# Two graph layers with relational messages, layer normalisation and a feed-forward block

A Trainium2 kernel in raw Bass, and a series of changes to it. Each change is traced through the code, then its result is given.

The kernel runs two graph layers over 1250 nodes held as ten blocks of 125 rows, and edges are sorted so that one-hot matmuls sum gathered table rows pair by pair. The vector engine adds each pair into `ACC0` or `ACC1` with `add_pair`, using block keys loaded into registers, and a slot is finished once its share of the `NP` pairs is in. The first layer's slots read and rewrite `XA`, while the second layer joins `ACC1` with the self term in `ACC0`, normalises into `xq`, runs a feed-forward block through `GP` and `perm_ps`, and adds the residual from `XA`. Each compute engine walks the same numbered steps in its own queue, and semaphores such as `tile_done`, `mm_free`, `w2_ready` and `dve_step` order the engines and the vector engine's own results. Matrix operands are kept as a high and a low fp16 part so that the products stay close to fp32.

## The inputs

The reference program's inputs, by name, type and shape:

~~~text
x: float32 [1250, 512]
src: int32 [21250]
dst: int32 [21250]
edge_type_4: int32 [21250]
L0_gnn_wc: float32 [512, 512]
L0_gnn_wn: float32 [512, 512]
L0_gnn_bias: float32 [512]
L1_gnn_self_W: float32 [512, 512]
L1_gnn_self_b: float32 [512]
L1_gnn_rel_W: float32 [4, 512, 512]
L1_gnn_rel_b: float32 [4, 512]
L1_gnn_ln1_w: float32 [512]
L1_gnn_ln1_b: float32 [512]
L1_gnn_W1: float32 [512, 1024]
L1_gnn_b1: float32 [1024]
L1_gnn_W2: float32 [1024, 512]
L1_gnn_b2: float32 [512]
L1_gnn_ln2_w: float32 [512]
L1_gnn_ln2_b: float32 [512]
~~~

## The kernel

This version passes the check below. Parts that the changes do not touch are left out, as marked.

~~~python
import concourse.bass as bass
from concourse import mybir
from contextlib import ExitStack
def build_gnn(nc, x, src, dst, etype, wc, wn, bias0, self_w, self_b, rel_w, rel_b, ln1_w, ln1_b, w1, b1, w2, b2,
              ln2_w, ln2_b, out):
    fp32, fp16, i32 = mybir.dt.float32, mybir.dt.float16, mybir.dt.int32
    ALU, ACT, AX = mybir.AluOpType, mybir.ActivationFunctionType, mybir.AxisListType
    N, D = x.shape
    E = src.shape[0]
    R = rel_w.shape[0]
    F = w1.shape[1]
    P = 128
    EPS = 1e-5
    BR = 125
    NB = N // BR
    KD, KF = D // P, F // P
    EP = 125
    EC = E // EP
    assert NB * BR == N and EP * EC == E and R == 4 and D == 512 and F == 1024
    MAGIC, SHIFT = 1049, 17
    assert all(v * MAGIC >> SHIFT == v // BR for v in range(N)) and N * MAGIC < 2 ** 24
    assert N <= 2047
    TYPE_AT = 8
    PAIR = 2 * P
    NP = (E + NB * (PAIR - 1)) // PAIR
    T = 2 * NP
    DONE = [NP * (j + 1) // NB for j in range(NB)]
    assert T % 8 == 0 and T % 4 == 0
    RING = 10
    BATCH = 8
    WIDE = 96
    assert NP <= WIDE and 4 * WIDE <= 512
    SORTS = -(-EC // BATCH)
    ONEHOTS = T // BATCH
    REP = 8
    BY_ACT = [[0 if n < 4 else 4 for n in range(SORTS)], [BATCH] * SORTS]
    ACT_PAID = [sum(1 for v in (BY_ACT[0] + BY_ACT[1])[:n] if v) for n in range(2 * SORTS + 1)]
    HS = 1024.0
    TO_TABLE = 2.0 ** -15
    WN, WC, REL, SELF, W1C, W2C, LNW, LNB = 0, 1, 2, 6, 7, 8, 9, 10
    NT = 11
    TR_IN = [3 + 4 * b // 3 for b in range(NB)]
    BETA_IN = [n + 3 for n in TR_IN]
    EARLY = 2
    ALPHA_IN = [b - EARLY for b in range(NB)]
    SCALE_B, SCALE_C = 15, 56
    SUM_LOADS = [0, 0, 1, 2]
    SUMS_A = [3, 5, 8, 10, 13]
    SUMS_C = [32, 37, 46, 50]
    RANK_B = [1, 2, 3, 4, 6, 7, 9, 11, 12]
    KEYS_B = [86, 88]
    SPLIT_B = [4, 9, 12, 14, 24]
    LOAD_B = [1, 3, 6, 8, 16]
    SELF_PLUS = 23
    RAWS = [0] * 5 + [0, 1, 2, 0, 0] + [0] * 8
    RAW_USE = [RAWS[:n].count(q) for n, q in enumerate(RAWS)]
    SORT_B = [16 + 3 * n for n in range(SORTS)]
    SORT_OF = {s: n for n, s in enumerate(SORT_B)}
    LISTS_C = NP + 1
    LAG = 2
    TRANS = 4
    LEAD = 4
    HALF = 7
    TAIL = 20
    def slots_at(step, after):
        return [j for j in range(NB) if DONE[j] + after == step]
    def halves_at(step):
        return [(j, h) for j in range(NB) for h in range(2 * R) if DONE[j] + HALF + h == step]
    def units_at(step):
        return [(j, m) for j in range(NB) for m in range(R) if DONE[j] + HALF + 2 * m + 2 == step]
    GROUPS = [[0, 1], [2, 3], [4, 5], [6], [7], [8], [9]]
    BASE = [DONE[g[-1]] for g in GROUPS]
    GROUP_OF = {j: (g, a) for g, slots in enumerate(GROUPS) for a, j in enumerate(slots)}
    RATE = [1] * (len(GROUPS) - 2) + [2, 2]
    def w1_at(step):
        return [(g, f) for g in range(len(GROUPS)) for f in range(KF)
                if BASE[g] + HALF + f // RATE[g] == step]
    def w2_at(step):
        return [(j, f) for g, slots in enumerate(GROUPS) for a, j in enumerate(slots) for f in range(KF)
                if BASE[g] + HALF + KF // RATE[g] + 2 + (a * (KF + 2) + f) // 2 == step]
    def out_at(step):
        return [j for j, f in w2_at(step - 1) if f == KF - 1]
    def last_at(step):
        return out_at(step - 1 - LAG)
    W2_ORDER = [j for s in range(NP + 40) for j, f in w2_at(s) if f == KF - 1]
    W1_ORDER = [u for s in range(NP + 40) for u in w1_at(s)]
    W1_AT = {u: n for n, u in enumerate(W1_ORDER)}
    W2_AT = {j: n for n, j in enumerate(W2_ORDER)}
    assert W2_ORDER == list(range(NB))
    SPLIT_C = [2, 6, 10, 14]
    NORM_AT = {("h1", j): j for j in range(NB)}
    for s in range(NP + 40):
        for j in slots_at(s, -1):
            NORM_AT["x1", j] = len(NORM_AT)
        for j in out_at(s):
            NORM_AT["y", j] = len(NORM_AT)
    TRU = {"rank0": 0, "scale_a": 1, "scale_b": 2, "rank1": 3}
    for s in range(NP + TAIL):
        if s == SCALE_C:
            TRU["scale_c"] = len(TRU)
        for j in slots_at(s, TRANS):
            TRU["h1", j] = len(TRU)
    for j in range(NB):
        TRU["x1", j] = len(TRU)
    MMU_A, MMU_B, MMU_S, MMU_C = NB, 2 * NB, 2 * NB + NB * R, 2 * NB + NB * (R + 1)
    AHEAD = 3
    SELF_IN = [j - AHEAD for j in range(NB)]
    beta_table = nc.dram_tensor("beta_table", [N, 2 * D], fp16, kind="Internal").ap()
    message_table = nc.dram_tensor("message_table", [N, R * 2 * D], fp16, kind="Internal").ap()
    tables = [beta_table, message_table.rearrange("n (r d) -> (n r) d", r=R)]
    ctx = ExitStack()
    with ctx:
        def sb(name, shape, dt=fp32):
            return ctx.enter_context(nc.sbuf_tensor(name, shape, dt))
        def ps(name, shape, dt=fp32):
            return ctx.enter_context(nc.psum_tensor(name, shape, dt))
        def sem(name):
            return ctx.enter_context(nc.semaphore(name))
        def words(shape, dt):
            n = 1
            for size in shape[1:]:
                n *= size
            return -(-(n * (2 if dt == fp16 else 4)) // 32) * 8
        def zone(name, *uses):
            got, most = [], 0
            for use in uses:
                with ExitStack() as stack:
                    got += [stack.enter_context(nc.sbuf_tensor(n, s, d)) for n, s, d in use]
# ... lines 129 to 131 left out
        CW = D + 2
        XA = sb("XA", [P, NB, D])
        def rank_scratch(l):
            return [(f"mask{l}", [EP, NB, EC], fp16), (f"seen{l}", [EP, NB, EC], fp16),
                    (f"place{l}", [EP, NB, EC], fp32), ("reach0", [1, NP, NB], fp16)]
# ... lines 137 to 139 left out
        ACC = [ACC0, ACC1]
        def h1T(j, part):
            return ACC0[:, j, :].bitcast(fp16)[:, part * KD * BR:(part + 1) * KD * BR]
        REL_W, wn_raw, wc_raw, WN_P, p2_rep, W1_P, W2_P = zone(
            "zone_weights", [("REL_W", [P, R, 2, KD, D], fp16)],
            [("wn_raw", [P, KD, D], fp32), ("wc_raw", [P, KD, D], fp32), ("WN_P", [P, 2, KD, D], fp16),
             ("p2_rep", [EP, EC, REP], fp16)],
            [("W1_P", [P, 2, KD, F], fp16), ("W2_P", [P, 2, KF, D], fp16)])
        SELF_W, beta_out, bias_raw, xq = zone("zone_self", [("SELF_W", [P, 2, KD, D], fp16)],
                                    [("beta_out", [P, 3, 2 * D], fp16), ("bias_raw", [R + 2, D], fp32)], [("xq", [P, 4, D], fp32)])
        raws = [sb("raw", [P, KD * D]), raw1, raw2]
        h0T, msg_out, GP, gl = zone("zone_h0T", [("h0T", [P, 2, NB, KD * BR], fp16)],
                                    [("msg_out", [P, 2, R, 2 * D], fp16)],
                                    [("GP", [P, 2, 2, KF, 2 * BR], fp16), ("gl", [P, 4, 2 * BR], fp32)])
        WC_P, h1, xT = zone("zone_h1", [("WC_P", [P, 2, KD, D], fp16)],
                                 [("h1", [P, 2, D], fp32)],
                                 [("xT", [P, 2, 2, KD, 2 * BR], fp16)])
        rows = sb("rows", [P, RING, 2 * D], fp16)
        onehot = sb("onehot", [P, 2, BATCH, P], fp16)
        plain, tileh, paid, LN1W, LN1B, LN2W, B2, LN2B, ob, mask1, seen1, place1, reach0 = zone(
            "zone_sort", [("plain", [P, 2, BATCH, PAIR], fp16), ("tileh", [P, BATCH, WIDE], fp16),
                          ("paid", [P, 2, BATCH, 2, WIDE], fp16)],
            [("LN1W", [P, D], fp32), ("LN1B", [P, D], fp32), ("LN2W", [P, D], fp32), ("B2", [P, D], fp32),
             ("LN2B", [P, D], fp32), ("ob", [P, 2, D], fp32)], rank_scratch(1))
        row_rep, tile_rep, p1_rep = (sb(n, [EP, EC, REP], fp16) for n in ("row_rep", "tile_rep", "p1_rep"))
        edges, pay_i, reach1 = zone("zone_edges", [("edges", [EP, 3, EC], i32)], [("pay_i", [P, 3, T], i32)],
# ... lines 166 to 174 left out
        BIAS = sb("BIAS", [P, D], fp16)
        SEL = sb("SEL", [P, R + 2, BR], fp16)
        b1_sb = sb("b1_sb", [P, KF])
        ln1_sb = sb("ln1_sb", [P, 2, KD])
        junk = sb("junk", [P, KF])
        b1_sum = sb("b1_sum", [P, 1])
        ident = sb("ident", [P, P])
# ... lines 182 to 205 left out
        S = s_i[:, 0, :].bitcast(fp32)
        RS = s_i[:, 1, :].bitcast(fp32)
        K = sb("K", [P, 14])
        K_WN, K_WC, K_SELF, K_REL, K_MSG, K_X, K_PRE, K_G, K_OUT, K_BIAS, K_MIN = 0, 1, 2, 3, 7, 8, 9, 10, 11, 12, 13
# ... lines 210 to 212 left out
        norms_sb = sb("norms_sb", [P, 4, 4])
        var, rstd, negmu, shift = (norms_sb[:, n, :] for n in range(4))
        minus_half = sb("minus_half", [P, 5])
        inv = sb("inv", [P, NB])
# ... lines 217 to 258 left out
        w2_ready, w2_free = sem("w2_ready"), sem("w2_free")
        y_ready = sem("y_ready")
        stored = [sem(f"stored{s}") for s in range(2)]
        block = ctx.enter_context(nc.Block())
        SPLITS = ((0, 112), (112, BR))
        XCUT = ((0, 5), (5, 10))
# ... lines 265 to 267 left out
        def _(sp):
# ... lines 269 to 273 left out
            for c, (a, b) in enumerate(XCUT):
                for lo, hi in SPLITS:
                    sp.dma_start(XA[lo:hi, a:b, :], xb[lo:hi, a:b, :]).then_inc(x_in[c], 16)
            sp.dma_start(wc_raw[:, :, :], wc.rearrange("(k p) n -> p k n", p=P)).then_inc(wc_in, 16)
            sp.dma_start(bias_raw[0:1, :], bias0.rearrange("(o n) -> o n", o=1)).then_inc(small_in, 16)
# ... lines 279 to 289 left out
            def load_raw(n):
                q = RAWS[n]
                if RAW_USE[n]:
                    sp.wait_ge(raw_free[q], RAW_USE[n])
                k, width = loads[n].shape[1:]
                sp.dma_start(raws[q][:, :].rearrange("p (k n) -> p k n", k=k), loads[n]).then_inc(raw_in[q], 16)
# ... lines 296 to 325 left out
            for j in range(NB):
                sp.wait_ge(keys_made, 2)
                at = sp.value_load(ids[0:1, 1, j:j + 1], min_val=0, max_val=NB - 1)
                sp.wait_ge(y_ready, j + 1)
                for lo, hi in SPLITS:
                    sp.dma_start(outb[lo:hi, bass.ds(at, 1), :], ob[lo:hi, j % 2, :].unsqueeze(1)
# ... lines 332 to 335 left out
        def _(pool):
            norms = [0]
            def inverse_std(s):
                norms[0] += 1
                pool.wait_ge(var_ready, norms[0])
                nc.gpsimd.tensor_tensor(rstd[0:BR, s:s + 1], var[0:BR, s:s + 1], minus_half[0:BR, 0:1], ALU.pow
                                        ).then_inc(rstd_made, 1)
# ... lines 343 to 358 left out
            for l in range(2):
                pool.wait_ge(lists_ready, l + 1)
                if l == 0:
                    for s in range(3):
                        pool.wait_ge(beta_stored[s], 32 * len(range(s, NB, 3)))
                else:
                    for s in range(2):
# ... lines 366 to 384 left out
        def _(act):
            steps = [0]
            def done(ins):
                ins.then_inc(act_step, 1)
                steps[0] += 1
                act.wait_ge(act_step, steps[0])
            def square_sum(of, to):
                return nc.scalar.activation(of, of, ACT.Square, accum_out=to)
# ... lines 393 to 401 left out
            def reps(l):
                act.wait_ge(reps_wanted, l + 1)
                nc.scalar.copy(p1_rep[:, :, :], p116[:, :].unsqueeze(2).to_broadcast([EP, EC, REP])
                               ).then_inc(reps_made, 1)
            def norm_sums(c):
                act.wait_ge(x_in[c], 32)
                for b in range(*XCUT[c]):
                    ins = nc.scalar.activation(H0[0:BR, b, :], XA[0:BR, b, :], ACT.Copy,
                                               accum_out=lnsum[0:BR, 0, b:b + 1])
                ins.then_inc(sums0, 1)
            def norm_squares(c):
                act.wait_ge(mean0, c + 1)
                for b in range(*XCUT[c]):
                    ins = nc.scalar.activation(H0[0:BR, b, :], XA[0:BR, b, :], ACT.Square,
                                               bias=lnsum[0:BR, 1, b:b + 1], accum_out=lnsum[0:BR, 2, b:b + 1])
                ins.then_inc(sums0, 1)
            def norm_relu(c):
                act.wait_ge(rstd0, c + 1)
                for b in range(*XCUT[c]):
                    nc.scalar.activation(H0[0:BR, b, :], XA[0:BR, b, :], ACT.Relu, scale=lnsum[0:BR, 3, b:b + 1],
                                         bias=lnsum[0:BR, 0, b:b + 1]).then_inc(h0_made, 1)
# ... lines 423 to 436 left out
            def h0T_split(b):
                act.wait_ge(h0T_ready, b + 1)
                nc.scalar.activation(h0T[:, 0, b, :], pair[b % 2][:, 0:KD * BR], ACT.Copy, scale=HS
                                     ).then_inc(h0T_high, 1)
            def beta_split(b):
                act.wait_ge(mm_ready, b + 1)
                if b >= 3:
                    act.wait_ge(beta_stored[b % 3], 32 * (b // 3))
                nc.scalar.activation(beta_out[0:BR, b % 3, 0:D], mm[b % 2][0:BR, :], ACT.Copy, scale=TO_TABLE
                                     ).then_inc(beta_high, 1)
            def raw_sum(n, to):
                q = RAWS[n]
                act.wait_ge(raw_in[q], 16 * (RAW_USE[n] + 1))
                square_sum(raws[q][:, :], to).then_inc(raw_free[q], 1)
# ... lines 451 to 480 left out
            def transposed(j):
                act.wait_ge(tr_ready, TRU["h1", j] + 1)
                act.wait_ge(x_kept, j + 1)
                nc.scalar.activation(h1T(j, 0), tr[:, 0:KD * BR], ACT.Copy, scale=HS).then_inc(hT_high, 1)
            for i in range(NP + TAIL):
                if i in SPLIT_B:
# ... lines 487 to 490 left out
                    if q == R:
                        act.wait_ge(self_plus, 1)
                        for s in range(3):
                            act.wait_ge(beta_stored[s], 32 * len(range(s, NB, 3)))
                    act.wait_ge(raw_in[RAWS[n]], 16 * (RAW_USE[n] + 1))
                    to = REL_W[:, q, 0] if q < R else SELF_W[:, 0]
# ... lines 497 to 533 left out
            def self_sum(j):
                u = MMU_S + j
                act.wait_ge(mm_ready, u + 1)
                nc.scalar.activation(ACC0[0:BR, j, 0:D], mm[u % 2][0:BR, :], ACT.Copy, scale=K[0:BR, K_SELF:K_SELF + 1]
                                     ).then_inc(self_made, 1)
                act.wait_ge(self_made, j + 1)
                act.sem_inc(mm_free, 1)
            for j in range(AHEAD):
                self_sum(j)
            for i in range(NP + 40):
# ... lines 544 to 563 left out
                for j in slots_at(i, TRANS + 1):
                    g, a = GROUP_OF[j]
                    act.wait_ge(tr_ready, TRU["x1", j] + 1)
                    if g >= 2 and a == 0:
                        act.wait_ge(mm_ready, MMU_C + W1_AT[g - 2, KF - 1] + 1)
                    nc.scalar.activation(xT[:, g % 2, 0, :, a * BR:(a + 1) * BR],
                                         tr[:, 0:KD * BR].rearrange("p (k n) -> p k n", k=KD), ACT.Copy,
                                         scale=K[:, K_X:K_X + 1]).then_inc(xT_high, 1)
                for g, f in w1_at(i - 1):
# ... lines 573 to 579 left out
                    if g >= 2 and f == 0:
                        act.wait_ge(w2_ready, GROUPS[g - 2][-1] + 1)
                    act.wait_ge(mm_free, MMU_C + u + 1)
                    nc.scalar.activation(GP[:, g % 2, 0, f, 0:nodes], gl[:, u % 4, 0:nodes], ACT.Copy,
                                         scale=K[:, K_G:K_G + 1]).then_inc(g_high, 1)
        @block.vector
        def _(dve):
            steps = [0]
            def mark(ins):
                ins.then_inc(dve_step, 1)
                steps[0] += 1
                return steps[0]
            def settle():
                dve.wait_ge(dve_step, steps[0])
            def done(ins):
                mark(ins)
                settle()
            V = nc.vector
# ... lines 598 to 618 left out
            def rank_scan(l):
                done(V.tensor_tensor_scan(seen[l][:, :, :].rearrange("p k j -> p (k j)"),
                                          ones16[0:EP, 0:1].to_broadcast([EP, NB * EC]),
                                          mask[l][:, :, :].rearrange("p k j -> p (k j)"), 0.0, ALU.mult, ALU.add))
                done(V.tensor_copy(last[:, 1:NB + 1], seen[l][:, :, EC - 1]))
                V.tensor_tensor(counts16[:, :], last[:, 1:NB + 1], last[:, 0:NB], ALU.subtract).then_inc(counts_made, 1)
# ... lines 625 to 642 left out
            def rank_places(l, ks):
                for k in ks:
                    mark(V.scalar_tensor_tensor(out=place[l][:, k, :], in0=seen[l][:, k, :],
                                                scalar=place_at[0:EP, l, k:k + 1], in1=mask[l][:, k, :], op0=ALU.add,
                                                op1=ALU.mult))
# ... lines 648 to 656 left out
            def rank_rows(l):
                mark(V.tensor_scalar(ib[:, :], ia[:, :], 8, None, ALU.logical_shift_right))
                done(V.tensor_scalar(ia[:, :], ia[:, :], PAIR - 1, None, ALU.bitwise_and))
                mark(V.tensor_copy(row_rep[:, :, :], ia[:, :].unsqueeze(2).to_broadcast([EP, EC, REP])))
            def rank_tiles(l):
                done(V.tensor_copy(tile_rep[:, :, :], ib[:, :].unsqueeze(2).to_broadcast([EP, EC, REP])))
# ... lines 663 to 682 left out
            def sort_onehots(l, n):
# ... lines 684 to 686 left out
                def wide(rep, width):
                    return rep[:, c, :].unsqueeze(2).to_broadcast([EP, cols, width // REP, REP])
                def numbers(width):
                    return iota16[0:EP, 0:width].rearrange("p (a r) -> p a r", r=REP).unsqueeze(1).to_broadcast(
                        [EP, cols, width // REP, REP])
                def made(t):
                    return t.rearrange("p c (a r) -> p c a r", r=REP)
# ... lines 694 to 710 left out
            def sorted_lists():
                by_pair = perm_ps[:, 0:4 * WIDE].rearrange("p (f h w) -> p h w f", f=2, h=2)
                return by_pair[:, 0, 0:NP, :], by_pair[:, 1, 0:NP, :]
            def pairs_of(tiles):
                return tiles.rearrange("p (w f) -> p w f", f=2)
            def lists(l):
# ... lines 717 to 721 left out
                else:
                    done(V.tensor_scalar(pairs_of(pay_i[:, 2, :]), p1, -1.0, 0.0, ALU.add, ALU.max))
                    mark(V.tensor_scalar(pay_i[:, 2, :], pay_i[:, 2, :], R, None, ALU.mult))
                    done(V.tensor_copy(pairs_of(pay_i[:, 0, :]), p2))
                    mark(V.tensor_scalar(pay_i[:, 1, :], pay_i[:, 0, :], TYPE_AT, None, ALU.logical_shift_right))
                    done(V.tensor_scalar(pay_i[:, 0, :], pay_i[:, 0, :], 2 ** TYPE_AT - 1, None, ALU.bitwise_and))
                    done(V.tensor_tensor(gidx[:, 1, :], pay_i[:, 2, :], pay_i[:, 1, :], ALU.add))
                    V.sem_inc(lists_ready, 1)
            def seg_reps(l):
                of = pairs_of(pay_i[:, 0, :]) if l else sorted_lists()[1]
                done(V.tensor_scalar(seg_rep[:, :, :].rearrange("p (w f) r -> p w f r", f=2),
                                     of.unsqueeze(3).to_broadcast([P, NP, 2, REP]), -1.0, None, ALU.add))
                V.sem_inc(perm_free, 1)
            def onehots(l, q):
                n = l * ONEHOTS + q
                if n >= 2:
                    dve.wait_ge(tile_done, BATCH * (n - 1))
                V.tensor_tensor(onehot[:, n % 2].rearrange("p c (a r) -> p c a r", r=REP),
                                iota16[:, 0:P].rearrange("p (a r) -> p a r", r=REP).unsqueeze(1).to_broadcast(
                                    [P, BATCH, P // REP, REP]),
                                seg_rep[:, q * BATCH:(q + 1) * BATCH, :].unsqueeze(2).to_broadcast(
                                    [P, BATCH, P // REP, REP]), ALU.is_equal).then_inc(onehot_made, 1)
            key_regs = [dve.alloc_register(f"key{u}") for u in range(4)]
            keys = [None] * 4
            def add_pair(l, i):
                if i % 4 == 0:
                    dve.load(key_regs, key_row[0:1, l, i:i + 4])
                    keys[:] = [dve.snap(r, min_val=0, max_val=NB - 1) for r in key_regs]
                n = l * NP + i
                dve.wait_ge(tile_done, 2 * (n + 1))
                dve.wait_ge(added, n)
                a = ACC[l][0:BR, bass.ds(keys[i % 4], 1), 0:D + 1]
                V.tensor_tensor(a, a, pair[n % 2][0:BR, 0:D + 1].unsqueeze(1), ALU.add).then_inc(added, 1)
            id_regs = [dve.alloc_register(f"id{u}") for u in range(2)]
            def block_id(row, j, u):
                dve.load(id_regs[u], ids[0:1, row, j:j + 1])
                return bass.ds(dve.snap(id_regs[u], min_val=0, max_val=NB - 1), 1)
            def moments(of, s):
                done(V.bn_stats(stats[0:BR, s, :], of))
                done(V.bn_aggr(mv[0:BR, s, :], stats[0:BR, s, :]))
                mark(V.tensor_scalar(negmu[0:BR, s:s + 1], mv[0:BR, s, 0:1], -1.0, None, ALU.mult))
                V.tensor_scalar(var[0:BR, s:s + 1], mv[0:BR, s, 1:2], EPS, None, ALU.add).then_inc(var_ready, 1)
            def scales(a, b, name):
# ... lines 765 to 771 left out
                done(V.tensor_scalar(t_q[:, w], t_f[:, w].bitcast(i32), 24, None, ALU.logical_shift_right))
                mark(V.tensor_scalar(s_e[:, 0, w], t_q[:, w], -1, 205, ALU.mult, ALU.add))
                done(V.tensor_scalar(s_e[:, 1, w], t_q[:, w], 49, None, ALU.add))
                done(V.tensor_scalar(s_i[:, :, w], s_e[:, :, w], 23, None, ALU.logical_shift_left))
            def const(k):
                return K[:, k:k + 1]
# ... lines 778 to 781 left out
            dve.wait_ge(consts, 2)
            mark(V.tensor_scalar(upper16[:, :], iota_f[:, :], index_p[:, 0:1], None, ALU.is_gt))
            mark(V.tensor_scalar(ident[:, :], iota_f[:, :], index_p[:, 0:1], None, ALU.is_equal))
            done(V.tensor_scalar(sel_at[:, 0:1], index_p[:, :], 32.0, -32.0, ALU.is_ge, ALU.mult))
            done(V.tensor_tensor(sel_at[:, 1:2], sel_at[:, 0:1], index_p[:, :], ALU.add))
            done(V.tensor_scalar(SEL[:, :, :], iota16[:, 0:R + 2].unsqueeze(2).to_broadcast([P, R + 2, BR]),
                                 sel_at[:, 1:2], HS, ALU.is_equal, ALU.mult))
            V.sem_inc(cleared, 1)
# ... lines 790 to 798 left out
            def mean_0(c):
                a, b = XCUT[c]
                dve.wait_ge(sums0, c + 1)
                V.tensor_scalar(lnsum[0:BR, 1, a:b], lnsum[0:BR, 0, a:b], -1.0 / D, None, ALU.mult).then_inc(mean0, 1)
            def var_0(c):
                a, b = XCUT[c]
                dve.wait_ge(sums0, c + 3)
                V.tensor_scalar(lnsum[0:BR, 2, a:b], lnsum[0:BR, 2, a:b], 1.0 / D, EPS, ALU.mult, ALU.add
                                ).then_inc(var0, 1)
            def shift_0(c):
                a, b = XCUT[c]
                dve.wait_ge(pow0, c + 1)
                V.tensor_tensor(lnsum[0:BR, 0, a:b], lnsum[0:BR, 1, a:b], lnsum[0:BR, 3, a:b], ALU.mult
                                ).then_inc(rstd0, 1)
# ... lines 813 to 817 left out
            def h0T_low_part(b):
                dve.wait_ge(h0T_high, b + 1)
                V.scalar_tensor_tensor(out=h0T[:, 1, b, :], in0=pair[b % 2][:, 0:KD * BR], scalar=HS,
                                       in1=h0T[:, 0, b, :], op0=ALU.mult, op1=ALU.subtract).then_inc(h0T_low, 1)
            def beta_low_part(b):
                dve.wait_ge(beta_high, b + 1)
                V.scalar_tensor_tensor(out=beta_out[0:BR, b % 3, D:2 * D], in0=mm[b % 2][0:BR, :], scalar=TO_TABLE,
                                       in1=beta_out[0:BR, b % 3, 0:D], op0=ALU.mult, op1=ALU.subtract
                                       ).then_inc(beta_low, 1)
            def weight_low(n, of, to, high, k):
                dve.wait_ge(w_high, n)
                return V.scalar_tensor_tensor(out=to, in0=of, scalar=S[0:to.shape[0], k:k + 1], in1=high, op0=ALU.mult,
                                              op1=ALU.subtract)
            for n in range(SORTS):
# ... lines 832 to 850 left out
                if n == SCALE_B + 3:
                    scales(WC, W1C, "scale_b")
                    mark(V.tensor_scalar(const(K_WC), RS[:, WC:WC + 1], 1.0 / HS, None, ALU.mult))
                    done(V.tensor_reduce(const(K_MIN), S[:, REL:SELF], AX.X, ALU.min))
                    mark(V.tensor_scalar(const(K_SELF), RS[:, SELF:SELF + 1], 1.0 / HS, None, ALU.mult))
                    mark(V.tensor_scalar(K[:, K_REL:K_REL + R], RS[:, REL:SELF], const(K_MIN), TO_TABLE, ALU.mult,
                                         ALU.mult))
                    done(V.reciprocal(const(K_MSG), const(K_MIN)))
                    mark(V.tensor_scalar(const(K_MSG), const(K_MSG), 32.0, None, ALU.mult))
                    done(V.tensor_tensor(sq6[:, :], S[0:R + 2, WC:W1C], ident[0:R + 2, 0:R + 2], ALU.mult))
                    done(V.tensor_reduce(K[0:R + 2, K_BIAS:K_BIAS + 1], sq6[:, :], AX.X, ALU.add))
                    V.sem_inc(scales_made, 1)
            def add_alpha(b):
                u = MMU_A + b
                dve.wait_ge(mm_ready, u + 1)
                V.scalar_tensor_tensor(out=XA[0:BR, b, :], in0=mm[u % 2][0:BR, :], scalar=K[0:BR, K_WC:K_WC + 1],
                                       in1=XA[0:BR, b, :], op0=ALU.mult, op1=ALU.add).then_inc(mm_free, 1)
            weight_low(3, wc_raw[:, :, :], WC_P[:, 1], WC_P[:, 0], WC).then_inc(w_low, 1)
            lists(0)
            V.scalar_tensor_tensor(out=BIAS[32:32 + R + 2, :], in0=bias_raw[:, :],
                                   scalar=K[0:R + 2, K_BIAS:K_BIAS + 1], in1=BIAS[0:R + 2, :], op0=ALU.mult,
                                   op1=ALU.subtract).then_inc(w_low, 1)
            seg_reps(0)
            onehots(0, 0)
            add_alpha(0)
            rank_keys(0)
            rank_ids(0)
            add_alpha(1)
            onehots(0, 1)
            dve.wait_ge(acc_clear, NB)
            for i in range(NP + TAIL):
                if i % 4 == 0 and 4 <= i < NP - 4:
                    onehots(0, i // 4 + 1)
                for b in range(EARLY, NB):
                    if ALPHA_IN[b] + 1 == i:
                        add_alpha(b)
                if i < NP:
                    add_pair(0, i)
                for j in slots_at(i, -1):
                    if j == 0:
                        dve.wait_ge(mm_free, MMU_B)
                    dve.wait_ge(added, DONE[j])
                    done(V.reciprocal(inv[0:BR, j:j + 1], ACC0[0:BR, j, D:D + 1]))
                    done(V.tensor_scalar(inv[0:BR, j:j + 1], inv[0:BR, j:j + 1], K[0:BR, K_WN:K_WN + 1], None,
                                         ALU.mult))
                    at = block_id(0, j, 0)
                    a = ACC0[0:BR, j, 0:D]
                    done(V.scalar_tensor_tensor(out=a.unsqueeze(1), in0=a.unsqueeze(1), scalar=inv[0:BR, j:j + 1],
                                                in1=XA[0:BR, at, :], op0=ALU.mult, op1=ALU.add))
                    if j >= 2:
                        dve.wait_ge(h1_made, j - 1)
                    moments(a, j % 2)
                    V.tensor_copy(XA[0:BR, at, :], a.unsqueeze(1)).then_inc(x_kept, 1)
                for q in range(R + 1):
                    if SPLIT_B[q] + 1 == i:
                        to = REL_W[:, q] if q < R else SELF_W[:, :]
                        n = 5 + q
                        weight_low(4 + q, raws[RAWS[n]][:, :].rearrange("p (k n) -> p k n", k=KD), to[:, 1],
                                   to[:, 0], REL + q).then_inc(w_low, 1)
                        dve.wait_ge(w_low, 4 + q)
                        V.sem_inc(raw_free[RAWS[n]], 1)
                if i == SELF_PLUS:
                    dve.wait_ge(raw_in[RAWS[5 + R]], 16 * (RAW_USE[5 + R] + 1))
                    for k in range(KD):
                        d = raws[RAWS[5 + R]][:, k * D + k * P:k * D + (k + 1) * P]
                        ins = V.tensor_tensor(d, d, ident[:, :], ALU.add)
                        if k == KD - 1:
                            ins.then_inc(self_plus, 1)
                        else:
                            mark(ins)
                if i == RANK_B[0]:
                    rank_blocks(1)
# ... lines 923 to 942 left out
                if i == SCALE_C - 1:
                    dve.wait_ge(sums_made, 4)
                    mark(V.tensor_tensor(tp[:, W1C:W2C + 1], lnsum[:, 0:4:2, 0], lnsum[:, 1:4:2, 0], ALU.add))
                    settle()
                    V.tensor_tensor(tp[:, W1C:W1C + 1], tp[:, W1C:W1C + 1], b1_sum[:, :], ALU.add).then_inc(sums_made, 1)
                if i == SCALE_C:
                    scales(W1C, NT, "scale_c")
                    mark(V.tensor_scalar(const(K_X), S[:, LNW:LNW + 1], 2.0 ** -5, None, ALU.mult))
                    done(V.tensor_tensor(const(K_PRE), RS[:, LNW:LNW + 1], RS[:, W1C:W1C + 1], ALU.mult))
                    mark(V.tensor_scalar(const(K_PRE), const(K_PRE), 2.0 ** 5, None, ALU.mult))
                    done(V.tensor_tensor(const(K_G), S[:, LNW:LNW + 1], S[:, W1C:W1C + 1], ALU.mult))
                    done(V.tensor_scalar(const(K_G), const(K_G), 2.0 ** -20, None, ALU.mult))
                    done(V.reciprocal(const(K_OUT), const(K_G)))
                    done(V.tensor_tensor(const(K_OUT), const(K_OUT), RS[:, W2C:W2C + 1], ALU.mult))
                    V.sem_inc(scales_made, 1)
                for j in slots_at(i, TRANS + 1):
                    dve.wait_ge(hT_high, j + 1)
                    V.scalar_tensor_tensor(out=h1T(j, 1), in0=tr[:, 0:KD * BR], scalar=HS, in1=h1T(j, 0), op0=ALU.mult,
# ... lines 961 to 971 left out
                    dve.wait_ge(msg_high, R * j + m + 1)
                    V.scalar_tensor_tensor(out=msg_out[0:BR, j % 2, m, D:2 * D], in0=mm[u % 2][0:BR, :],
                                           scalar=K[0:BR, K_REL + m:K_REL + m + 1],
                                           in1=msg_out[0:BR, j % 2, m, 0:D], op0=ALU.mult, op1=ALU.subtract
                                           ).then_inc(msg_low, 1)
                    dve.wait_ge(msg_low, R * j + m + 1)
                    V.sem_inc(mm_free, 1)
                if i in SORT_OF:
                    sort_onehots(1, SORT_OF[i])
            dve.wait_ge(acc_clear, 2 * NB)
            dve.wait_ge(ln_in, 80)
            def second_norm(j):
                dve.wait_ge(w2_ready, j + 1)
                done(V.scalar_tensor_tensor(out=xq[0:BR, j % 4, :], in0=perm_ps[0:BR, :],
                                            scalar=K[0:BR, K_OUT:K_OUT + 1], in1=xq[0:BR, j % 4, :], op0=ALU.mult,
                                            op1=ALU.add))
                V.sem_inc(w2_free, 1)
                v = xq[0:BR, j % 4, :]
                moments(v, 2 + j % 2)
                mark(V.scalar_tensor_tensor(out=v, in0=v, scalar=mv[0:BR, 2 + j % 2, 0:1], in1=LN2W[0:BR, :],
                                            op0=ALU.subtract, op1=ALU.mult))
            def output(j):
                if j >= 2:
                    dve.wait_ge(stored[j % 2], 32 * (j // 2))
                dve.wait_ge(rstd_made, NORM_AT["y", j] + 1)
                settle()
                at = block_id(1, j, 1)
                v = xq[0:BR, j % 4, :]
                done(V.scalar_tensor_tensor(out=v, in0=v, scalar=rstd[0:BR, 2 + j % 2:3 + j % 2], in1=LN2B[0:BR, :],
                                            op0=ALU.mult, op1=ALU.add))
                V.tensor_tensor(ob[0:BR, j % 2, :].unsqueeze(1), v.unsqueeze(1), XA[0:BR, at, :], ALU.add
                                ).then_inc(y_ready, 1)
            for i in range(NP + 40):
                if i % 4 == 0 and 4 <= i < NP - 4:
                    onehots(1, i // 4 + 1)
                for g, f in w1_at(i - 2):
                    u = W1_AT[g, f]
                    nodes = len(GROUPS[g]) * BR
                    dve.wait_ge(g_high, u + 1)
                    V.scalar_tensor_tensor(out=GP[:, g % 2, 1, f, 0:nodes], in0=gl[:, u % 4, 0:nodes],
                                           scalar=const(K_G), in1=GP[:, g % 2, 0, f, 0:nodes], op0=ALU.mult,
                                           op1=ALU.subtract).then_inc(g_low, 1)
                if i < NP:
                    add_pair(1, i)
                for j in slots_at(i, -1):
                    dve.wait_ge(added, NP + DONE[j])
                    done(V.tensor_scalar(inv[0:BR, j:j + 1], ACC1[0:BR, j, D:D + 1], 1.0, None, ALU.max))
                    done(V.reciprocal(inv[0:BR, j:j + 1], inv[0:BR, j:j + 1]))
                    done(V.tensor_scalar(inv[0:BR, j:j + 1], inv[0:BR, j:j + 1], K[0:BR, K_MSG:K_MSG + 1], None,
                                         ALU.mult))
                    at = block_id(2, j, 0)
                    v = xq[0:BR, j % 4, :]
                    if j == 0:
                        dve.wait_ge(self_made, NB)
                    done(V.scalar_tensor_tensor(out=v.unsqueeze(1), in0=ACC1[0:BR, j, 0:D].unsqueeze(1),
                                                scalar=inv[0:BR, j:j + 1], in1=ACC0[0:BR, at, 0:D], op0=ALU.mult,
                                                op1=ALU.add))
                    moments(v, j % 2)
                    mark(V.scalar_tensor_tensor(out=v, in0=v, scalar=mv[0:BR, j % 2, 0:1], in1=LN1W[0:BR, :],
                                                op0=ALU.subtract, op1=ALU.mult))
                for j in slots_at(i, LAG):
                    v = xq[0:BR, j % 4, :]
                    dve.wait_ge(rstd_made, NORM_AT["x1", j] + 1)
                    settle()
                    V.scalar_tensor_tensor(out=v, in0=v, scalar=rstd[0:BR, j % 2:j % 2 + 1], in1=LN1B[0:BR, :],
                                           op0=ALU.mult, op1=ALU.add).then_inc(x1_made, 1)
                for q in range(4):
                    if SPLIT_C[q] + 1 == i:
                        n = 14 + q
                        h = q % 2
                        k, of, col = ((2, W1_P, W1C), (4, W2_P, W2C))[q // 2]
                        weight_low(9 + q, raws[0][:, :].rearrange("p (k n) -> p k n", k=k),
                                   of[:, 1, k * h:k * h + k], of[:, 0, k * h:k * h + k], col).then_inc(w_low, 1)
                        dve.wait_ge(w_low, 9 + q)
                        V.sem_inc(raw_free[0], 1)
                for j in slots_at(i, TRANS + 1):
                    g, a = GROUP_OF[j]
                    dve.wait_ge(xT_high, j + 1)
                    V.scalar_tensor_tensor(out=xT[:, g % 2, 1, :, a * BR:(a + 1) * BR],
                                           in0=tr[:, 0:KD * BR].rearrange("p (k n) -> p k n", k=KD),
                                           scalar=const(K_X), in1=xT[:, g % 2, 0, :, a * BR:(a + 1) * BR],
                                           op0=ALU.mult, op1=ALU.subtract).then_inc(xT_low, 1)
                    dve.wait_ge(xT_low, j + 1)
                    V.sem_inc(tr_free, 1)
                    done(V.tensor_tensor(xq[0:BR, j % 4, :], xq[0:BR, j % 4, :], B2[0:BR, :], ALU.add))
                for j in out_at(i):
                    second_norm(j)
                for j in last_at(i):
                    output(j)
        @block.tensor
        def _(pe):
            def mul(*a, **k):
                return nc.tensor.matmul(*a, **k)
            def tr_bank(name):
                pe.wait_ge(tr_free, TRU[name])
                return tr
            def mm_bank(u):
                if u >= 2:
                    pe.wait_ge(mm_free, u - 1)
                return mm[u % 2]
            def rank_totals(l):
                pe.wait_ge(counts_made, l + 1)
                bank = tr_bank(f"rank{l}")
                mul(bank[0:EP, 0:NB], upper16[0:EP, 0:EP], counts16[:, :], start=True, stop=True)
                mul(bank[:, NB:2 * NB], ones16[0:EP, :], counts16[:, :], start=True, stop=True).then_inc(tr_ready, 1)
            def scale_sums(a, b, name, made):
                pe.wait_ge(sums_made, made)
                bank = tr_bank(name)
                mul(bank[:, 32:32 + b - a], twos[:, :], tp[:, a:b], start=True, stop=True).then_inc(tr_ready, 1)
            def whole_bank(first):
                return mul(perm_ps[:, 0:4 * WIDE], zeros16[:, 0:P], zeros16[:, :], start=first, stop=not first)
# ... lines 1083 to 1106 left out
            def of_h1(j):
                return lambda part, k: h1T(j, part)[:, k * BR:(k + 1) * BR]
            def of_h0(b):
                return lambda part, k: h0T[:, part, b, k * BR:(k + 1) * BR]
# ... lines 1111 to 1160 left out
            for i in range(NP + TAIL):
# ... lines 1162 to 1168 left out
                if i == SCALE_C:
                    scale_sums(W1C, NT, "scale_c", 5)
                for j in slots_at(i, TRANS):
                    pe.wait_ge(h1_made, j + 1)
                    bank = tr_bank(("h1", j))
# ... lines 1174 to 1193 left out
            def self_unit(j):
                if j == 0:
                    pe.wait_ge(w_low, 4 + R)
                u = MMU_S + j
                bank = mm_bank(u)[0:BR, :]
                three_terms(bank, of_h1(j), lambda part, k: SELF_W[:, part, k, :], range(KD), True, False)
                mul(bank, SEL[:, R + 1, :], BIAS[:, :], start=False, stop=True).then_inc(mm_ready, 1)
            for j in range(AHEAD):
                self_unit(j)
            for i in range(NP + 40):
                if i < NP:
                    gather_pair(1, i)
                for j in range(AHEAD, NB):
                    if SELF_IN[j] == i:
                        self_unit(j)
                for j in slots_at(i, TRANS):
                    pe.wait_ge(x1_made, j + 1)
                    bank = tr_bank(("x1", j))
# ... lines 1212 to 1215 left out
                for g, f in w1_at(i):
                    u = MMU_C + W1_AT[g, f]
                    nodes = len(GROUPS[g]) * BR
                    if f == 0:
                        pe.wait_ge(xT_low, GROUPS[g][-1] + 1)
                        if g == 0:
                            pe.wait_ge(w_low, 10)
# ... lines 1223 to 1230 left out
                for j, f in w2_at(i):
# ... lines 1232 to 1243 left out
                    mul(bank, high, W2_P[:, 1, f, :], start=False, stop=False)
                    ins = mul(bank, low, W2_P[:, 0, f, :], start=False, stop=(f == KF - 1))
                    if f == KF - 1:
                        ins.then_inc(w2_ready, 1)
_INS = ['x', 'src', 'dst', 'edge_type_4', 'L0_gnn_wc', 'L0_gnn_wn', 'L0_gnn_bias', 'L1_gnn_self_W', 'L1_gnn_self_b',
        'L1_gnn_rel_W', 'L1_gnn_rel_b', 'L1_gnn_ln1_w', 'L1_gnn_ln1_b', 'L1_gnn_W1', 'L1_gnn_b1', 'L1_gnn_W2',
        'L1_gnn_b2', 'L1_gnn_ln2_w', 'L1_gnn_ln2_b']
def kernel(**inputs):
# ... lines 1252 to 1257 left out
    for name in _INS:
        a = _np.ascontiguousarray(inputs[name])
        arrays[f"in_{name}_dram"] = a
        args.append(nc.dram_tensor(f"in_{name}_dram", a.shape, _mybir.dt.from_np(a.dtype), kind="ExternalInput").ap())
    shape = inputs['x'].shape
    args.append(nc.dram_tensor("out_0_dram", shape, _mybir.dt.float32, kind="ExternalOutput").ap())
# ... lines 1264 to 1267 left out
~~~

## The check

Each version is built for the chip and then run in the instruction-level simulator with its race detector on. The run must end, and the outputs must be finite and agree with the reference within bounds. A version can fail by a data race (a PSUM bank conflict among them), a semaphore race, a deadlock, NaN or inf, wrong values, a read of memory that it has not written, or a refusal by the build. The simulator fills memory that was never written with NaN and refuses most reads of bytes that still belong to an earlier tile.

## Change 1, to the kernel above

~~~diff
--- before.py
+++ after.py
@@ -884,6 +884,8 @@
                 for b in range(EARLY, NB):
                     if ALPHA_IN[b] + 1 == i:
                         add_alpha(b)
+                for j in slots_at(i, -1):
+                    at = block_id(0, j, 0)
                 if i < NP:
                     add_pair(0, i)
                 for j in slots_at(i, -1):
@@ -893,7 +895,6 @@
                     done(V.reciprocal(inv[0:BR, j:j + 1], ACC0[0:BR, j, D:D + 1]))
                     done(V.tensor_scalar(inv[0:BR, j:j + 1], inv[0:BR, j:j + 1], K[0:BR, K_WN:K_WN + 1], None,
                                          ALU.mult))
-                    at = block_id(0, j, 0)
                     a = ACC0[0:BR, j, 0:D]
                     done(V.scalar_tensor_tensor(out=a.unsqueeze(1), in0=a.unsqueeze(1), scalar=inv[0:BR, j:j + 1],
                                                 in1=XA[0:BR, at, :], op0=ALU.mult, op1=ALU.add))
@@ -993,14 +994,13 @@
             def output(j):
                 if j >= 2:
                     dve.wait_ge(stored[j % 2], 32 * (j // 2))
+                at = block_id(1, j, 1)
                 dve.wait_ge(rstd_made, NORM_AT["y", j] + 1)
                 settle()
-                at = block_id(1, j, 1)
                 v = xq[0:BR, j % 4, :]
-                done(V.scalar_tensor_tensor(out=v, in0=v, scalar=rstd[0:BR, 2 + j % 2:3 + j % 2], in1=LN2B[0:BR, :],
-                                            op0=ALU.mult, op1=ALU.add))
-                V.tensor_tensor(ob[0:BR, j % 2, :].unsqueeze(1), v.unsqueeze(1), XA[0:BR, at, :], ALU.add
-                                ).then_inc(y_ready, 1)
+                V.scalar_tensor_tensor(out=ob[0:BR, j % 2, :].unsqueeze(1), in0=v.unsqueeze(1),
+                                       scalar=rstd[0:BR, 2 + j % 2:3 + j % 2], in1=XA[0:BR, at, :], op0=ALU.mult,
+                                       op1=ALU.add).then_inc(y_ready, 1)
             for i in range(NP + 40):
                 if i % 4 == 0 and 4 <= i < NP - 4:
                     onehots(1, i // 4 + 1)
@@ -1011,6 +1011,8 @@
                     V.scalar_tensor_tensor(out=GP[:, g % 2, 1, f, 0:nodes], in0=gl[:, u % 4, 0:nodes],
                                            scalar=const(K_G), in1=GP[:, g % 2, 0, f, 0:nodes], op0=ALU.mult,
                                            op1=ALU.subtract).then_inc(g_low, 1)
+                for j in slots_at(i, -1):
+                    at = block_id(2, j, 0)
                 if i < NP:
                     add_pair(1, i)
                 for j in slots_at(i, -1):
@@ -1019,7 +1021,6 @@
                     done(V.reciprocal(inv[0:BR, j:j + 1], inv[0:BR, j:j + 1]))
                     done(V.tensor_scalar(inv[0:BR, j:j + 1], inv[0:BR, j:j + 1], K[0:BR, K_MSG:K_MSG + 1], None,
                                          ALU.mult))
-                    at = block_id(2, j, 0)
                     v = xq[0:BR, j % 4, :]
                     if j == 0:
                         dve.wait_ge(self_made, NB)
@@ -1054,6 +1055,8 @@
                     dve.wait_ge(xT_low, j + 1)
                     V.sem_inc(tr_free, 1)
                     done(V.tensor_tensor(xq[0:BR, j % 4, :], xq[0:BR, j % 4, :], B2[0:BR, :], ALU.add))
+                    old = XA[0:BR, block_id(1, j, 1), :]
+                    mark(V.tensor_tensor(old, old, LN2B[0:BR, :].unsqueeze(1), ALU.add))
                 for j in out_at(i):
                     second_norm(j)
                 for j in last_at(i):
~~~

The change moves the `block_id` loads ahead of `add_pair` and earlier in `output`, adds `LN2B` into `XA` beforehand, and fuses the end of `output` into one instruction. Two things are to be checked: whether each `XA` block gets `LN2B` exactly once, after its other readers and complete before `output` reads it, and whether `at` from `id_regs[0]` still names slot j's block after `add_pair`.

The new add stands under `slots_at(i, TRANS + 1)`, which yields each of the ten slots once, and `block_id(1, j, 1)` takes row 1 of `ids`, by which `sp` also stores slot j into `outb`. The alphas and slot reads of `XA` come before the second loop. Its last writer, the `tensor_copy` with `x_kept`, is ordered through `hT_high`, for which the vector engine waits in the first loop. The add is marked, so the `done` in `second_norm` and the `settle()` in `output` wait for it. The Trainium skill's page "VectorE: DVE Perf Modes" names such a semaphore among the cures for a stale same-engine read-after-write. The fused instruction then adds `XA` plus one `LN2B` to `v` times `rstd`.

`add_pair` loads only `key_regs`, four registers apart from `id_regs`. Both `slots_at(i, -1)` loops have the same step, and since `NP` is at least 10 the `DONE` values differ, so both yield the same single j. The add and `output` load `id_regs[1]`, and `at` inside `output` is local. `at` still names slot j's block.

Verdict: it passes the check.

Result: the version passed the check.

## Change 2, on top of change 1

~~~diff
--- before.py
+++ after.py
@@ -71,13 +71,15 @@
     GROUPS = [[0, 1], [2, 3], [4, 5], [6], [7], [8], [9]]
     BASE = [DONE[g[-1]] for g in GROUPS]
     GROUP_OF = {j: (g, a) for g, slots in enumerate(GROUPS) for a, j in enumerate(slots)}
-    RATE = [1] * (len(GROUPS) - 2) + [2, 2]
+    HALF_C = 6
+    RATE = [3 - len(g) for g in GROUPS]
+    BEHIND = [7, 7, 7, 7, 3, 3, 3]
     def w1_at(step):
         return [(g, f) for g in range(len(GROUPS)) for f in range(KF)
-                if BASE[g] + HALF + f // RATE[g] == step]
+                if BASE[g] + HALF_C + f // RATE[g] == step]
     def w2_at(step):
         return [(j, f) for g, slots in enumerate(GROUPS) for a, j in enumerate(slots) for f in range(KF)
-                if BASE[g] + HALF + KF // RATE[g] + 2 + (a * (KF + 2) + f) // 2 == step]
+                if BASE[g] + HALF_C + BEHIND[g] + (a * (KF + 2) + f) // 2 == step]
     def out_at(step):
         return [j for j, f in w2_at(step - 1) if f == KF - 1]
     def last_at(step):
~~~

The change starts the `w1_at` steps one step earlier through `HALF_C`, sets `RATE` by group size, and sets the distance to `w2_at` by the `BEHIND` table. Two things are to be checked: whether each `GP` column's `g_low` can be raised without waiting on work the tensor engine issues after its `w2_at` use, and whether `second_norm` reads `perm_ps` before the next slot's accumulation starts there.

`RATE` becomes [1, 1, 1, 2, 2, 2, 2]. Slot 0 waits for `mm_free` at `MMU_B` = 20 in step `DONE[0] - 1`, and the tenth alpha comes in step 8, so `NP` is at least 90 and neighbouring `DONE` lie at least 9 apart. After `BASE`, a paired group has column f in step 6 + f, its `g_low` in 8 + f, its use in 13 + f // 2; f = 7 gives 13, 15, 16. Group 3 has 6, 8 and 13 plus f // 2, the last three 6, 8 and 9 plus f // 2. Every `g_low` stands a step or more before its use. The scalar engine's `w2_ready` wait for group g - 2 is closest at `DONE[5]` + 21 against `DONE[7]` + 7, also earlier work.

`second_norm` waits for `w2_ready`, reads `perm_ps` under `done` and raises `w2_free`, all untouched, one step after the last column. Within a pair that column is 16 and the next slot starts at 18. Slot 5 ends at `DONE[5]` + 21, and slot 6 starts at `DONE[6]` + 13, at least `DONE[5]` + 22. `gather_pair` precedes `w2_at` in a step, so the read never depends on the next accumulation.

Verdict: it passes the check.

Result: the version passed the check.

## Change 3, to the kernel above

This one passes the check and is taken as given; a later change starts from it.

~~~diff
--- before.py
+++ after.py
@@ -1011,6 +1011,8 @@
                     V.scalar_tensor_tensor(out=GP[:, g % 2, 1, f, 0:nodes], in0=gl[:, u % 4, 0:nodes],
                                            scalar=const(K_G), in1=GP[:, g % 2, 0, f, 0:nodes], op0=ALU.mult,
                                            op1=ALU.subtract).then_inc(g_low, 1)
+                for j in slots_at(i, -1):
+                    at = block_id(2, j, 0)
                 if i < NP:
                     add_pair(1, i)
                 for j in slots_at(i, -1):
~~~

## Change 4, on top of change 3

~~~diff
--- before.py
+++ after.py
@@ -884,6 +884,8 @@
                 for b in range(EARLY, NB):
                     if ALPHA_IN[b] + 1 == i:
                         add_alpha(b)
+                for j in slots_at(i, -1):
+                    at = block_id(0, j, 0)
                 if i < NP:
                     add_pair(0, i)
                 for j in slots_at(i, -1):
@@ -893,7 +895,6 @@
                     done(V.reciprocal(inv[0:BR, j:j + 1], ACC0[0:BR, j, D:D + 1]))
                     done(V.tensor_scalar(inv[0:BR, j:j + 1], inv[0:BR, j:j + 1], K[0:BR, K_WN:K_WN + 1], None,
                                          ALU.mult))
-                    at = block_id(0, j, 0)
                     a = ACC0[0:BR, j, 0:D]
                     done(V.scalar_tensor_tensor(out=a.unsqueeze(1), in0=a.unsqueeze(1), scalar=inv[0:BR, j:j + 1],
                                                 in1=XA[0:BR, at, :], op0=ALU.mult, op1=ALU.add))
@@ -1011,8 +1012,6 @@
                     V.scalar_tensor_tensor(out=GP[:, g % 2, 1, f, 0:nodes], in0=gl[:, u % 4, 0:nodes],
                                            scalar=const(K_G), in1=GP[:, g % 2, 0, f, 0:nodes], op0=ALU.mult,
                                            op1=ALU.subtract).then_inc(g_low, 1)
-                for j in slots_at(i, -1):
-                    at = block_id(2, j, 0)
                 if i < NP:
                     add_pair(1, i)
                 for j in slots_at(i, -1):
~~~

The change moves the first layer's `block_id(0, j, 0)` ahead of `add_pair` and removes the second layer's early `block_id(2, j, 0)`, keeping the later one. Two things are to be checked: whether `at` still names slot j's block when `XA` is read and written after `add_pair`, and whether the second layer loads its own `at` before it indexes `ACC0`.

The early `at = block_id(0, j, 0)` loads row 0, entry j of `ids` into `id_regs[0]`. `add_pair(0, i)` follows and loads only `key_regs`, four other registers. It writes `ACC0` and never `ids`. The second `slots_at(i, -1)` loop is evaluated for the same step. `NP` is (`E` + 2550) // 256, at least 10, so the `DONE` values are distinct and both loops yield the same single j. No other `block_id` call is printed for the first loop's slot, so the snapped value serves both `in1=XA[0:BR, at, :]` and `V.tensor_copy(XA[0:BR, at, :], a.unsqueeze(1))`. The waits on `mm_free` and `added` keep their places ahead of those accesses.

In the second loop the removed early load was overwritten before any use in the version it starts from. The remaining `at = block_id(2, j, 0)` stands after the last scaling of `inv` and before the `scalar_tensor_tensor` with `in1=ACC0[0:BR, at, 0:D]`. Each of the ten slots loads its own row 2 entry, so no value from the first layer reaches that read.

Verdict: it passes the check.

Result: the version passed the check.

## Change 5, to the kernel above

~~~diff
--- before.py
+++ after.py
@@ -1019,7 +1019,6 @@
                     done(V.reciprocal(inv[0:BR, j:j + 1], inv[0:BR, j:j + 1]))
                     done(V.tensor_scalar(inv[0:BR, j:j + 1], inv[0:BR, j:j + 1], K[0:BR, K_MSG:K_MSG + 1], None,
                                          ALU.mult))
-                    at = block_id(2, j, 0)
                     v = xq[0:BR, j % 4, :]
                     if j == 0:
                         dve.wait_ge(self_made, NB)
~~~

The change removes the `block_id(2, j, 0)` assignment to `at` from the second layer's slot code. Two things are to be checked: whether the `self_made` wait covers whichever block of `ACC0` the `scalar_tensor_tensor` reads, and whether `at` at that read names slot j's block from row 2 of `ids`.

`self_sum(j)` on the scalar engine writes `ACC0[0:BR, j, 0:D]` and raises `self_made` once per slot, ten in all. The vector engine waits at j == 0 with `dve.wait_ge(self_made, NB)`, so all ten blocks hold their self term before the first read. `block_id` bounds its value between 0 and `NB - 1`, so whichever block `at` names is written, and the read is no race.

With the line removed, nothing in the second loop assigns this `at`; the one inside `output` is local and comes from `id_regs[1]`. The name keeps the value of the last assignment printed in the first loop, `block_id(0, j, 0)` for j = 9, and `id_regs[0]` is not loaded again. All ten slots therefore read the same block of `ACC0`. It is chosen by row 0, which holds block numbers for `XA`, while `ACC0` is indexed by first-layer slot. At least nine slots add another slot's self term to `ACC1`, and the wrong sum goes through the normalisation and the feed-forward block into the output.

Verdict: it gives wrong values.

Result: the version gave wrong values.

~~~text
output 0 (1250, 512): relative error 6.417e-01 (under 2e-2 is asked for); farthest at (510, 214): 8.453338623046875 for -2.1250109672546387
~~~
